# A change to a kernel

A Trainium2 kernel in raw Bass. Each change is traced through the code before it is run; then its result is given, and at the end why.

## The inputs

The reference program's inputs, by name, type and shape:

~~~text
x: float32 [8, 256, 256]
condB_t: float32 [8]
itok_B_34_63: int32 [8]
fside_Bx16xSxS_0: float32 [8, 16, 256, 256]
mask_Bx1xSxS_bk0: bool [8, 1, 256, 256]
L0_cond_W1: float32 [128, 512]
L0_cond_b1: float32 [512]
L0_cond_W2: float32 [512, 512]
L0_cond_b2: float32 [512]
L0_cond_Wsc: float32 [512, 256]
L0_cond_bsc: float32 [256]
L0_cond_Wsh: float32 [512, 256]
L0_cond_bsh: float32 [256]
L0_cond_gamma: float32 [256, 256]
L0_cond_beta: float32 [256, 256]
L0_cond_W_in: float32 [256, 256]
L0_cond_b_in: float32 [256]
L0_cond_W_out: float32 [256, 256]
L0_cond_b_out: float32 [256]
L1_cond_W_ada: float32 [256, 512]
L1_cond_b_ada: float32 [512]
L1_cond_Wq: float32 [256, 256]
L1_cond_bq: float32 [256]
L1_cond_Wk: float32 [256, 256]
L1_cond_bk: float32 [256]
L1_cond_Wv: float32 [256, 256]
L1_cond_bv: float32 [256]
L1_cond_Wo: float32 [256, 256]
L1_cond_bo: float32 [256]
L1_cond_W1: float32 [256, 1024]
L1_cond_b1: float32 [1024]
L1_cond_W2: float32 [1024, 256]
L1_cond_b2: float32 [256]
L1_cond_g2: float32 [256]
L1_cond_beta2: float32 [256]
~~~

## The kernel

This version passes the check below. Parts that the changes do not touch are left out, as marked.

~~~python
from contextlib import ExitStack
# ... lines 2 to 7 stand in the diff
ACT = mybir.ActivationFunctionType
P = 128
B, S, D = 8, 256, 256
H, DH = 16, 16
E = 128
HID = 4 * E
FF = 1024
NC = D // P
NF = FF // P
NH = HID // P
GROUPS, GH = 4, 4
# ... lines 19 to 26 left out
ARC = 3.1415925
# ... lines 28 to 37 stand in the diff
    WAT[_name] = (sum(k * n for _, k, n in WAT.values()), _k, _n)
NW = sum(k * n for _, k, n in WAT.values())
CAT = {}
# ... lines 41 to 47 stand in the diff
    return 8 * chunk + 2 * band + odd, band, chunk, odd
def hold(engine):
    engine.nop(nofuse=True)
class Chain:
    def __init__(self, sem, per, held=False):
        self.sem, self.per, self.held = sem, per, held
    def start(self, b, at=0):
        self.b, self.at = b, at
        return self
    def link(self, engine, instruction):
        self.at += 1
        assert self.at <= self.per
        instruction.then_inc(self.sem, 1)
        engine.wait_ge(self.sem, self.b * self.per + self.at)
        if self.held:
            hold(engine)
def need(engine, sem, value):
    if not isinstance(value, int) or value > 0:
        engine.wait_ge(sem, value)
def build(nc, x_tok, x_feat, cond_t, step_t, fside, mask, gbT, wmain, wcond, vecs, consts, rows, out):
    with ExitStack() as ctx:
        def sb(name, shape, dt=F32):
            return ctx.enter_context(nc.sbuf_tensor(name, shape, dt))
        def psum(name):
            return ctx.enter_context(nc.psum_tensor(name, [P, 512], F32))
# ... lines 73 to 83 stand in the diff
        tsi = sb("tsi", [P, B], I32)
        bns = sb("bns", [P, B, 6])
        bna = sb("bna", [P, B, 2])
        st1 = sb("st1", [P, 2, B])
        mean1 = sb("mean1", [P, B])
        rstd1 = sb("rstd1", [P, B])
# ... lines 90 to 97 left out
        half_sc = sb("half_sc", [P, NC, B])
# ... lines 99 to 111 stand in the diff
        mst = sb("mst", [P, 6])
        mag = sb("mag", [P, 2])
        mst2 = sb("mst2", [P, 2])
        x1 = sb("x1", [P, NC, D])
# ... lines 116 to 123 stand in the diff
        bias = sb("bias", [P, GROUPS, GH, NC * S])
        sneg = sb("sneg", [P, 2, NC, S])
        negmax = sb("negmax", [P, NC, H])
        prob = sb("prob", [P, 2, NC, S])
# ... lines 128 to 134 stand in the diff
        x2b = sb("x2b", [P, NC * D])
        x2n = sb("x2n", [P, NC * D])
        hT = sb("hT", [P, NC, S])
        room = sb("room", [P, B, NC * S])
# ... lines 139 to 145 stand in the diff
                "bs": sb(f"{name}_bs", [P, NC, 6]), "ba": sb(f"{name}_ba", [P, NC, 2])}
        ln2, ln3, ln4 = (newton_buffers(f"ln{i}", n) for i, n in ((2, 1), (3, NC), (4, NC)))
        score = [psum("score0"), psum("score1")]
        trans = [psum("trans0"), psum("trans1")]
        context = psum("context")
        M0, M1, M2 = psum("M0"), psum("M1"), psum("M2")
        def W(name):
            at, k, n = WAT[name]
            return w[:, at:at + k * n].rearrange("p (k n) -> p k n", k=k)
# ... lines 155 to 157 left out
        def col(name, i=0, n=1):
            return vec[:, COLS[name][0] + i:COLS[name][0] + i + n]
        def halves(t):
            return t[:, :].rearrange("p (c n) -> p c n", c=2)
        small_loaded, weights_loaded, cond_loaded, xall_loaded = map(
            sem, ("small_loaded", "weights_loaded", "cond_loaded", "xall_loaded"))
        x_loaded, mask_loaded = sem("x_loaded"), sem("mask_loaded")
        bias_loaded = [sem(f"bias_loaded{g}") for g in range(GROUPS)]
        out_stored = sem("out_stored")
        ident_ready, zeros_ready = sem("ident_ready"), sem("zeros_ready")
# ... lines 168 to 179 stand in the diff
        mst_ready, mst_done, seed2, rs2, wout_done, x1_ready = map(
# ... lines 181 to 188 stand in the diff
        seed4, rs4, x2b_ready, x2n_ready, n2t_done, hT_ready = map(
            sem, ("seed4", "rs4", "x2b_ready", "x2n_ready", "n2t_done", "hT_ready"))
        ff1_done, u_ready, uth_ready, f_ready, ff2_done, out_ready = map(
            sem, ("ff1_done", "u_ready", "uth_ready", "f_ready", "ff2_done", "out_ready"))
        v_apply, v_ln2a, v_ln2b, v_ln3, v_ln4 = (
            Chain(sem(n), k) for n, k in (("v_apply", 4), ("v_ln2a", 2), ("v_ln2b", 4), ("v_ln3", 4), ("v_ln4", 4)))
        p_rs2, p_rs3, p_rs4 = (Chain(sem(n), 6, True) for n in ("p_rs2", "p_rs3", "p_rs4"))
        def mm(pe, o, lhsT, rhs, start=True, stop=True):
            return nc.tensor.matmul(o, lhsT, rhs, start=start, stop=stop)
        block = ctx.enter_context(nc.Block())
        def turns_of_the_loop(engine, turn):
            turn(-1, False, True, False)
            turn(0, True, True, False)
            with engine.Fori(1, B - 1) as b:
                turn(b, True, True, True)
            turn(B - 1, True, False, True)
            turn(B, False, False, True)
        @block.sync
        def _(sp):
            sp.dma_start(vec[:, :], vecs).then_inc(small_loaded, 16)
# ... lines 209 to 235 stand in the diff
            nc.gpsimd.memset(ident[:, :], 0.0).then_inc(zeros_ready, 1)
            nc.gpsimd.memset(mean_of[:, :], 1.0 / P).then_inc(ident_ready, 1)
            nc.gpsimd.memset(vpad[:, :, :, :], 0.0).then_inc(ident_ready, 1)
# ... lines 239 to 241 left out
            def rsqrt(b, chain, t, n, seeded, done):
# ... lines 243 to 247 left out
                for i in range(3):
# ... lines 249 to 252 left out
                    for j in range(n):
                        a = nc.gpsimd.tensor_scalar(t["r"][:, j:j + 1], t["a"][:, j:j + 1], 1.5,
                                                    r[:, j:j + 1], ALU.add, ALU.mult)
                    if i < 2:
# ... lines 257 to 295 stand in the diff
            pe.wait_ge(ident_ready, 3)
            pe.wait_ge(st1_ready, 1)
            mm(pe, M1[:, 0:2 * B], mean_of[:, :], st1[:, :, :]).then_inc(st1_done, 1)
            pe.wait_ge(cond_loaded, 16)
# ... lines 300 to 315 left out
            last.then_inc(w2_done, 1)
            pe.wait_ge(h2_ready, 1)
            for j, name in enumerate(("wsc", "wsh")):
                for m in range(NC):
                    for k in range(NH):
                        at = (j * NC + m) * B
# ... lines 322 to 350 stand in the diff
                for k in range(NC):
                    for i in range(GH):
# ... lines 353 to 357 left out
            def features_out(bank, name, src):
                for m in range(NC):
                    for k in range(NC):
                        last = mm(pe, bank[:, m * S:(m + 1) * S], W(name)[:, k, m * P:(m + 1) * P], src[:, k, :],
                                  k == 0, k == NC - 1)
                return last
            def tokens_out(bank, name, src, add=None):
                for t in range(NC):
                    for k in range(NC):
                        last = mm(pe, bank[:, t * D:(t + 1) * D], src[:, k, t * P:(t + 1) * P], W(name)[:, k, :],
                                  k == 0, k == NC - 1)
                    if add is not None:
                        for c in range(NC):
                            last = nc.tensor.matmul(bank[:, t * D + c * P:t * D + (c + 1) * P],
                                                    add[:, c, t * P:(t + 1) * P], ident[:, :],
                                                    start=False, stop=True, is_transpose=True,
                                                    skip_group_check=True)
                return last
            def turned(bank, src):
                for c in range(NC):
                    for t in range(NC):
                        last = nc.tensor.transpose(bank[:, c * S + t * P:c * S + (t + 1) * P],
                                                   src[:, t * D + c * P:t * D + (c + 1) * P], ident[:, :])
                return last
# ... lines 382 to 394 left out
            def filler(b, s, pre, post, att):
                if s == 1 and att:
                    need(pe, out_ready, b - 1)
                    pe.wait_ge(xaT_ready, 2 * b + 2)
# ... lines 399 to 405 stand in the diff
                    for c in range(NC):
                        for t in range(NC):
                            last = nc.tensor.transpose(
# ... lines 409 to 459 stand in the diff
                        scores(b, s)
                    if s == 1 and post:
                        values(b - 1, GROUPS - 1)
                    if att and s % 4 == 1 and s > 1:
                        values(b, s // 4 - 1)
                    filler(b, s, pre, post, att)
                    if s == 0:
                        if post:
                            turn_probs(b - 1, 15)
                    elif att:
                        turn_probs(b, s - 1)
            turns_of_the_loop(pe, turn)
        @block.scalar
        def _(act):
# ... lines 474 to 481 left out
            def exps(b, n):
# ... lines 483 to 491 left out
                last.then_inc(exp_done, 1)
# ... lines 493 to 518 stand in the diff
                    for i in range(2):
                        m = 2 * j + i
                        nc.scalar.activation(uT[:, m, :], bank[:, i * S:(i + 1) * S], ACT.Identity,
                                             bias=col("ff1", m)).then_inc(u_ready, 1)
# ... lines 523 to 559 stand in the diff
        def _(dve):
# ... lines 561 to 608 left out
            v.tensor_scalar(var1[:, :], var1[:, :], EPS, None, ALU.add).then_inc(var1_ready, 1)
            dve.wait_ge(h1t_ready, 1)
            silu(h1t[:, :, :], h1[:, :, :]).then_inc(h1s_ready, 1)
            dve.wait_ge(wada_done, 1)
# ... lines 613 to 620 stand in the diff
            v.reciprocal(rstd1[:, :], rstd1[:, :])
            dve.wait_ge(weights_loaded, 48)
            v.tensor_scalar(W("ff2"), W("ff2"), 0.5, None, ALU.mult)
            dve.wait_ge(wsc_done, 1)
            plus_col(half_sc[:, :, :], small(M0, 0, NC), "bsc", NC)
# ... lines 626 to 633 stand in the diff
                dve.wait_ge(bias_ready, 16 * b + n + 1)
# ... lines 635 to 642 left out
                last.then_inc(smax_done, 1)
# ... lines 644 to 658 stand in the diff
            def silu_out(b, k):
                dve.wait_ge(tanh_ready, 2 * b + 1 + k)
                if k == 0:
# ... lines 662 to 668 stand in the diff
                                            ALU.arith_shift_right))
                v.tensor_scalar(t["s"][:, :], t["h"][:, :], -1.0, SEED, ALU.mult, ALU.add).then_inc(seeded, 1)
# ... lines 671 to 681 left out
            def token_norm(o, x, t):
                for i in range(NC):
                    last = v.tensor_scalar(o[:, i * D:(i + 1) * D], x[:, i, :], t["ba"][:, i, 0:1],
                                           t["r"][:, i:i + 1], ALU.subtract, ALU.mult)
                return last
            def before(b, s, pre, post, att):
                if s == 0 and post:
                    dve.wait_ge(exp_done, 16 * b)
                    v.reciprocal(rinv[:, :, :], rsum[:, :, :]).then_inc(rinv_ready, 1)
                    dve.wait_ge(rinv_ready, b)
                    need(dve, r_done, b - 1)
# ... lines 693 to 748 stand in the diff
                    hold(dve)
                    c.link(dve, v.bn_aggr(ln2["ba"][:, 0, :], mst[:, :]))
                    v.tensor_copy(mag[:, 0:1], ln2["ba"][:, 0, 0:1])
# ... lines 752 to 758 stand in the diff
                    c.link(dve, v.scalar_tensor_tensor(out=ln2["a"][:, :], in0=mst2[:, 0:1], scalar=mst2[:, 0:1],
# ... lines 760 to 775 stand in the diff
                        softmax_max(b, s)
                    before(b, s, pre, post, att)
# ... lines 778 to 784 stand in the diff
def kernel(**inputs):
# ... lines 786 to 796 left out
    consts = np.zeros((P, NCST), np.float32)
    consts[:, C_F0] = np.concatenate([f0, f0])
# ... lines 799 to 806 stand in the diff
    l0, l1 = "L0_cond_", "L1_cond_"
    arrays = {
# ... lines 809 to 817 left out
        "wcond": np.concatenate([rows_of(a[n]) for n in (
# ... lines 819 to 827 stand in the diff
# ... lines 828 to 836 left out
~~~

## The check

Each version is built for the chip and then run in the instruction-level simulator with its race detector on. The run must end, and the outputs must be finite and agree with the reference within bounds. A version can fail by a data race, a semaphore race, a deadlock, NaN or inf, wrong values, a read of memory that it has not written, or a refusal by the build. The simulator fills memory that was never written with NaN and refuses most reads of bytes that still belong to an earlier tile. The race detector takes semaphore waits and drains, with what follows from them, as order. Queue order serves between TensorE's matmuls and transposes, except in the row-tile case below; on another engine it does not order a compute instruction's write after an earlier compute instruction's read, whatever the distance. It also counts as data races, when nothing orders them, two engines on one PSUM bank and 32-partition quadrant, reads included; two matmuls from different row tiles of one tiling mode into one bank and quadrant; and two Pool instructions in which different Q7 cores both read or both write the same 16 partitions, the cores being counted from each operand's start partition. A wait on an engine's compute instruction covers its earlier compute instructions. Most reads of SBUF or PSUM bytes last written under another tensor's name are refused, padding included.

## Change 1, to the kernel above

~~~diff
--- before.py
+++ after.py
@@ -2,6 +2,7 @@
 import concourse.bass as bass
 from concourse import mybir
 F32 = mybir.dt.float32
+F32R = mybir.dt.float32r
 I32 = mybir.dt.int32
 U8 = mybir.dt.uint8
 ALU = mybir.AluOpType
@@ -28,10 +29,10 @@
 SEED = 1597463007.0
 COLS = {}
 for _name, _n in (("b1", NH), ("b2", NH), ("bsc", NC), ("bsh", NC), ("b_in", NC), ("ada", 2 * NC),
-                  ("bq", NC), ("bk", NC), ("ff1", NF), ("g2", NC), ("beta2", NC)):
+                  ("bq", NC), ("bk", NC), ("bv", NC), ("bo", NC), ("ff1", NF), ("g2", NC), ("beta2", NC)):
     COLS[_name] = (sum(n for _, n in COLS.values()), _n)
 NCOL = sum(n for _, n in COLS.values())
-C_F0, C_T0, C_O0, C_F1, C_EVEN, C_ODD, NCST = range(7)
+C_F0, C_T0, C_O0, C_F1, NCST = range(5)
 WAT = {}
 for _name, _k, _n in (("in", NC, D), ("out", NC, D), ("q", NC, D), ("k", NC, D), ("v", NC, D),
                       ("o", NC, D), ("ff1", NC, FF), ("ff2", NF, D)):
@@ -41,7 +42,17 @@
 for _name, _k, _n in (("w1", 1, HID), ("w2", NH, HID), ("wsc", NH, D), ("wsh", NH, D), ("wada", NC, 2 * D)):
     CAT[_name] = (sum(k * n for _, k, n in CAT.values()), _k, _n)
 NCW = sum(k * n for _, k, n in CAT.values())
-R_OUT, R_V, R_O, R_FF2 = range(4)
+R_OUT, R_FF2, NROW = range(3)
+HI, LO = range(2)
+STACK = ((HI, LO, HI), (HI, HI, LO))
+KROWS = 3 * DH
+ACT_MOVES = (2, 5, 8, 11, 14)
+def moved(b, n):
+    if isinstance(n, int) and n < 0:
+        b, n = b - 1, n + 16
+    by_act = n in ACT_MOVES
+    each = len(ACT_MOVES) if by_act else 16 - len(ACT_MOVES)
+    return by_act, b * each + sum((m in ACT_MOVES) == by_act for m in range(n + 1))
 def head_at(n):
     g, band = divmod(n, GH)
     chunk, odd = divmod(g, 2)
@@ -73,11 +84,10 @@
         def sem(name):
             return ctx.enter_context(nc.semaphore(name))
         w = sb("w", [P, NW])
-        cw = sb("cw", [P, NCW])
         gb = sb("gb", [P, 2, NC * S])
         vec = sb("vec", [P, NCOL])
         cst = sb("cst", [P, NCST])
-        brow = sb("brow", [P, 4, D])
+        brow = sb("brow", [P, NROW, D])
         ident = sb("ident", [P, P])
         mean_of = sb("mean_of", [P, P])
         tb = sb("tb", [P, B])
@@ -99,13 +109,14 @@
         half_sh = sb("half_sh", [P, NC, B])
         ada = sb("ada", [P, 2 * NC, B])
         bq4 = sb("bq4", [P, NC])
-        bkp = sb("bkp", [P, 2, NC])
+        bov = sb("bov", [P, NC])
         xt = sb("xt", [P, NC * D])
         xf = sb("xf", [P, NC * S])
         xb = sb("xb", [P, NC * D])
-        lna = sb("lna", [P, NC * S])
-        lnz = sb("lnz", [P, NC * S])
-        lny = sb("lny", [P, NC * S])
+        lnw = sb("lnw", [P, 2, NC * S])
+        lna, lny = lnw[:, 0, :], lnw[:, 1, :]
+        qk_full = lnw
+        qk_part = sb("qk_part", [P, 2, 2, NC * S], F32R)
         lnt = sb("lnt", [P, NC * S])
         hin = sb("hin", [P, NC * S])
         mid = sb("mid", [P, NC * S])
@@ -116,8 +127,8 @@
         xn = sb("xn", [P, NC * D])
         xaT = sb("xaT", [P, NC, S])
         xres = sb("xres", [P, NC, S])
-        qT = sb("qT", [P, NC, S])
-        kT = sb("kT", [P, 2, NC, S])
+        stack = sb("stack", [64, 2, H, S], F32R)
+        parts = nc.dram_tensor("parts", [2, 2, P, NC * S], F32R).ap()
         vpad = sb("vpad", [P, NC, H, 2 * DH])
         m8 = sb("m8", [P, NC * S], U8)
         maskneg = sb("maskneg", [P, NC * S])
@@ -128,7 +139,10 @@
         rsum = sb("rsum", [P, NC, H])
         rinv = sb("rinv", [P, NC, H])
         rinvx = sb("rinvx", [P, NC, H, DH])
-        probT = sb("probT", [P, 2 * GH, NC * S])
+        room2 = sb("room2", [P, 2 * GH * NC * S + NF * S])
+        probT = room2[:, 0:2 * GH * NC * S].rearrange("p (n s) -> p n s", n=2 * GH)
+        fT = room2[:, 2 * GH * NC * S:].rearrange("p (m s) -> p m s", m=NF)
+        cw = room2
         rbc = sb("rbc", [P, NC * S])
         ctxT = sb("ctxT", [P, NC, S])
         x2 = sb("x2", [P, NC, D])
@@ -139,7 +153,6 @@
         uT = room[:, 0:NF // 2, :].rearrange("p a (m n) -> p (a m) n", m=2)
         uth = room[:, NF // 2:NF, :].rearrange("p a (m n) -> p (a m) n", m=2)
         xall = room
-        fT = sb("fT", [P, NF, S])
         outt = sb("outt", [P, NC * D])
         def newton_buffers(name, n):
             return {k: sb(f"{name}_{k}", [P, n], I32 if k in ("h", "s") else F32) for k in "vhsnar"} | {
@@ -168,12 +181,12 @@
         st1_ready, st1_done, var1_ready, std1_ready, angle_ready, emb_ready, embt_ready, embs_ready = map(
             sem, ("st1_ready", "st1_done", "var1_ready", "std1_ready", "angle_ready", "emb_ready",
                   "embt_ready", "embs_ready"))
-        w1_done, h1_ready, h1t_ready, h1s_ready, w2_done, h2_ready, wsc_done, wada_done, setup_ready = map(
+        w1_done, h1_ready, h1t_ready, h1s_ready, w2_done, h2_ready, wsc_done, wada_done, bov_done, setup_ready = map(
             sem, ("w1_done", "h1_ready", "h1t_ready", "h1s_ready", "w2_done", "h2_ready", "wsc_done",
-                  "wada_done", "setup_ready"))
+                  "wada_done", "bov_done", "setup_ready"))
         v_setup = Chain(sem("v_setup"), 64)
-        bias_ready, qk_done, smax_done, exp_done, tr_done, pt_done = map(
-            sem, ("bias_ready", "qk_done", "smax_done", "exp_done", "tr_done", "pt_done"))
+        bias_ready, qk_done, smax_done, exp_done, tr_done, pt_dve, pt_act = map(
+            sem, ("bias_ready", "qk_done", "smax_done", "exp_done", "tr_done", "pt_dve", "pt_act"))
         pv_done = sem("pv_done")
         xb_ready, y_ready, tanh_ready, hin_ready, win_done, mid_ready = map(
             sem, ("xb_ready", "y_ready", "tanh_ready", "hin_ready", "win_done", "mid_ready"))
@@ -181,8 +194,10 @@
             sem, ("mst_ready", "mst_done", "seed2", "rs2", "wout_done", "x1_ready"))
         seed3, rs3, xn_ready, nt_done, xaT_ready, xres_ready = map(
             sem, ("seed3", "rs3", "xn_ready", "nt_done", "xaT_ready", "xres_ready"))
-        q_done, k_done, v_done, qk_ready, v_ready = map(
-            sem, ("q_done", "k_done", "v_done", "qk_ready", "v_ready"))
+        q_done, k_done, v_done, full_ready, hi_ready, lo_ready, parts_stored, stack_loaded0, stack_loaded1, v_ready = map(
+            sem, ("q_done", "k_done", "v_done", "full_ready", "hi_ready", "lo_ready", "parts_stored",
+                  "stack_loaded0", "stack_loaded1", "v_ready"))
+        stack_loaded = (stack_loaded0, stack_loaded1)
         mask_ready, mask_read = sem("mask_ready"), sem("mask_read")
         rinv_ready, rinvx_ready, r_done, r_ready, ctx_ready, wo_done, x2_ready = map(
             sem, ("rinv_ready", "rinvx_ready", "r_done", "r_ready", "ctx_ready", "wo_done", "x2_ready"))
@@ -209,27 +224,66 @@
             sp.dma_start(cst[:, :], consts).then_inc(small_loaded, 16)
             sp.dma_start(tb[:, :], cond_t.partition_broadcast(P)).then_inc(small_loaded, 16)
             sp.dma_start(tsi[:, :], step_t.partition_broadcast(P)).then_inc(small_loaded, 16)
-            sp.dma_start(cw[:, :], wcond).then_inc(cond_loaded, 16)
+            sp.dma_start(cw[:, 0:NCW], wcond).then_inc(cond_loaded, 16)
             sp.dma_start(xall[:, :, :], x_feat.rearrange("b p n -> p b n")).then_inc(xall_loaded, 16)
             sp.dma_start(gb[:, :, :], gbT).then_inc(weights_loaded, 16)
             sp.dma_start(brow[:, :, :], rows.partition_broadcast(P)).then_inc(weights_loaded, 16)
             sp.dma_start(w[:, :], wmain).then_inc(weights_loaded, 16)
-            def turn(b, att, pre, post):
+            def load_x(b):
+                need(sp, xb_ready, b)
+                need(sp, v_apply.sem, 4 * b - 3)
+                hold(sp)
+                sp.dma_start(xf[:, :], x_feat[b, :, :]).then_inc(x_loaded, 16)
+                sp.dma_start(xt[:, :], x_tok[b, :, :]).then_inc(x_loaded, 16)
+            def load_bias(b, g):
+                need(sp, smax_done, 16 * (b - 1) + GH * (g + 1))
+                hold(sp)
+                sp.dma_start(bias[:, g, :, :], fside[b, g, :, :]).then_inc(bias_loaded[g], 16)
+            def restack(b, c):
+                for i in range(2):
+                    for j, part in enumerate(STACK[i]):
+                        sp.dma_start(
+                            stack[DH * j:DH * (j + 1), i, 8 * c:8 * c + 8, :].bitcast(F32),
+                            parts[i, part, :, c * S:(c + 1) * S].rearrange("(h d) s -> d h s", d=DH).bitcast(F32))\
+                          .then_inc(stack_loaded[c], 16)
+            def turn(b, att, pre, post, more_x=True):
                 if pre:
-                    need(sp, xb_ready, b + 1)
-                    need(sp, v_apply.sem, 4 * b + 1)
-                    sp.dma_start(xt[:, :], x_tok[b + 1, :, :]).then_inc(x_loaded, 16)
-                    sp.dma_start(xf[:, :], x_feat[b + 1, :, :]).then_inc(x_loaded, 16)
                     need(sp, mask_ready, b + 1)
+                    hold(sp)
                     sp.dma_start(m8[:, :], mask[b + 1, :, :]).then_inc(mask_loaded, 16)
-                for g in range(GROUPS):
-                    if post and g == GROUPS - 1:
-                        sp.wait_ge(out_ready, b)
-                        sp.dma_start(out[b - 1, :, :], outt[:, :]).then_inc(out_stored, 16)
-                    if pre:
-                        need(sp, smax_done, 16 * b + GH * (g + 1))
-                        sp.dma_start(bias[:, g, :, :], fside[b + 1, g, :, :]).then_inc(bias_loaded[g], 16)
-            turns_of_the_loop(sp, turn)
+                    load_bias(b + 1, 0)
+                    load_bias(b + 1, 1)
+                if more_x and pre:
+                    load_x(b + 2)
+                if pre:
+                    load_bias(b + 1, 2)
+                    for i in range(2):
+                        sp.wait_ge(hi_ready, 2 * b + 3 + i)
+                        sp.wait_ge(lo_ready, 2 * b + 3 + i)
+                        hold(sp)
+                        sp.dma_start(parts[i, :, :, :].rearrange("a p n -> p a n").bitcast(F32),
+                                     qk_part[:, i, :, :].bitcast(F32)).then_inc(parts_stored, 16)
+                    sp.wait_ge(parts_stored, 32 * b + 64)
+                    need(sp, qk_done, 16 * b + 8)
+                    hold(sp)
+                    restack(b + 1, 0)
+                if post:
+                    sp.wait_ge(out_ready, b)
+                    hold(sp)
+                    sp.dma_start(out[b - 1, :, :], outt[:, :]).then_inc(out_stored, 16)
+                if pre:
+                    load_bias(b + 1, 3)
+                    need(sp, qk_done, 16 * b + 16)
+                    hold(sp)
+                    restack(b + 1, 1)
+            load_x(0)
+            turn(-1, False, True, False)
+            turn(0, True, True, False)
+            with sp.Fori(1, B - 2) as b:
+                turn(b, True, True, True)
+            turn(B - 2, True, True, True, False)
+            turn(B - 1, True, False, True)
+            turn(B, False, False, True)
             sp.wait_ge(out_stored, 16 * B)
         @block.gpsimd
         def _(pool):
@@ -257,39 +311,43 @@
                         c.link(pool, a)
                     r = t["r"][:, :]
                 a.then_inc(done, 1)
-            def mask_group(b, g):
-                pool.wait_ge(bias_loaded[g], 16 * b + 16)
-                for i in range(GH):
+            def mask_heads(b, g, heads):
+                if 0 in heads:
+                    pool.wait_ge(bias_loaded[g], 16 * b + 16)
+                for i in heads:
                     nc.gpsimd.tensor_tensor(bias[:, g, i, :], bias[:, g, i, :], maskneg[:, :],
                                             ALU.add).then_inc(bias_ready, 1)
             pool.wait_ge(weights_loaded, 48)
             def turn(b, att, pre, post):
-                if att:
-                    mask_group(b, GROUPS - 1)
                 if pre:
                     need(pool, x1_ready, b + 1)
                     pool.wait_ge(x_loaded, 32 * b + 64)
                     nc.gpsimd.tensor_tensor(halves(xb), halves(xt),
                                             brow[:, R_OUT, :].unsqueeze(1).to_broadcast([P, NC, D]),
                                             ALU.add).then_inc(xb_ready, 1)
+                if att:
+                    mask_heads(b, 3, (0, 1))
+                if pre:
+                    rsqrt(b + 1, p_rs2, ln2, 1, seed2, rs2)
+                if att:
+                    mask_heads(b, 3, (2,))
                 if post:
                     rsqrt(b - 1, p_rs4, ln4, NC, seed4, rs4)
-                    pool.wait_ge(x2_ready, b)
                     need(pool, out_ready, b - 1)
                     nc.gpsimd.tensor_tensor(halves(x2b), x2[:, :, :],
                                             brow[:, R_FF2, :].unsqueeze(1).to_broadcast([P, NC, D]),
                                             ALU.add).then_inc(x2b_ready, 1)
+                if att:
+                    mask_heads(b, 3, (3,))
                 if pre:
-                    rsqrt(b + 1, p_rs2, ln2, 1, seed2, rs2)
+                    rsqrt(b + 1, p_rs3, ln3, NC, seed3, rs3)
                     pool.wait_ge(mask_loaded, 16 * b + 32)
                     need(pool, bias_ready, 16 * (b + 1))
                     hold(pool)
                     nc.gpsimd.tensor_scalar(maskneg[:, :], m8[:, :], MASKED, None, ALU.mult).then_inc(mask_ready, 1)
                     pool.wait_ge(mask_ready, b + 2)
-                    mask_group(b + 1, 0)
-                    rsqrt(b + 1, p_rs3, ln3, NC, seed3, rs3)
-                    mask_group(b + 1, 1)
-                    mask_group(b + 1, 2)
+                    for g in range(3):
+                        mask_heads(b + 1, g, range(GH))
             turns_of_the_loop(pool, turn)
         @block.tensor
         def _(pe):
@@ -322,29 +380,38 @@
                         last = mm(pe, M0[:, at:at + B], CW(name)[:, k, m * P:(m + 1) * P], h2[:, k, :],
                                   k == 0, k == NH - 1)
             last.then_inc(wsc_done, 1)
+            pe.wait_ge(weights_loaded, 48)
+            pe.wait_ge(small_loaded, 64)
+            for m in range(NC):
+                for k in range(NC):
+                    last = mm(pe, M1[:, m:m + 1], W("o")[:, k, m * P:(m + 1) * P],
+                              col("bv", k), k == 0, k == NC - 1)
+            last.then_inc(bov_done, 1)
             pe.wait_ge(setup_ready, 1)
             def scores(b, n):
                 h, band, c, odd = head_at(n)
-                rows_ = slice(32 * band, 32 * band + 32)
-                pe.wait_ge(qk_ready, 6 * b + 6)
-                if n < 2:
-                    need(pe, smax_done, 16 * b + n - 1)
-                else:
-                    pe.wait_ge(smax_done, 16 * b + n - 1)
+                if n % 8 == 0:
+                    pe.wait_ge(stack_loaded[c], 96 * b + 96)
+                need(pe, smax_done, 16 * b + n - 1)
                 for t in range(NC):
-                    last = mm(pe, score[n % 2][:, t * S:(t + 1) * S], qT[rows_, c, t * P:(t + 1) * P],
-                              kT[rows_, odd, c, :])
+                    last = mm(pe, score[n % 2][:, t * S:(t + 1) * S], stack[0:KROWS, 0, h, t * P:(t + 1) * P],
+                              stack[0:KROWS, 1, h, :])
                 last.then_inc(qk_done, 1)
+            def turned_out(b, n):
+                by_act, count = moved(b, n)
+                need(pe, pt_act if by_act else pt_dve, count)
             def turn_probs(b, n):
                 pe.wait_ge(exp_done, 16 * b + n + 1)
-                need(pe, pt_done, 16 * b + n - 1)
+                turned_out(b, n - 2)
                 for k in range(NC):
                     for t in range(NC):
                         last = nc.tensor.transpose(trans[n % 2][:, k * S + t * P:k * S + (t + 1) * P],
                                                    prob[:, n % 2, t, k * P:(k + 1) * P], ident[:, :])
                 last.then_inc(tr_done, 1)
             def values(b, g):
-                pe.wait_ge(pt_done, 16 * b + GH * (g + 1))
+                for n in range(GH * g, GH * (g + 1)):
+                    if n + 1 == GH * (g + 1) or moved(0, n)[0] != moved(0, GH * g + GH - 1)[0]:
+                        turned_out(b, n)
                 pe.wait_ge(v_ready, b + 1)
                 if g == 0:
                     need(pe, ctx_ready, b)
@@ -399,7 +466,7 @@
                     tokens_out(M1, "v", xaT).then_inc(v_done, 1)
                 if s == 1 and post:
                     if att:
-                        pe.wait_ge(qk_ready, 6 * b + 6)
+                        pe.wait_ge(full_ready, 4 * b + 4)
                     else:
                         pe.wait_ge(u_ready, 8 * b - 8)
                     pe.wait_ge(rinvx_ready, b)
@@ -409,51 +476,51 @@
                                 M2[:, c * S + t * P:c * S + (t + 1) * P],
                                 rinvx[:, t, 8 * c:8 * c + 8, :].rearrange("p h d -> p (h d)"), ident[:, :])
                     last.then_inc(r_done, 1)
+                if s == 2 and pre:
+                    pe.wait_ge(hin_ready, 2 * b + 3)
+                    need(pe, full_ready, 4 * b + 2)
+                    features_out(M0, "in", halves(hin)).then_inc(win_done, 1)
                 if s == 3 and post:
                     pe.wait_ge(ctx_ready, b)
                     if att:
                         pe.wait_ge(v_ready, b + 1)
                     else:
                         pe.wait_ge(out_ready, b - 1)
-                    pe.wait_ge(xres_ready, b)
+                    pe.wait_ge(xres_ready, 2 * b)
                     tokens_out(M1, "o", ctxT, xres).then_inc(wo_done, 1)
-                if s == 4 and pre:
-                    pe.wait_ge(hin_ready, 2 * b + 3)
-                    need(pe, qk_ready, 6 * b + 6)
-                    features_out(M0, "in", halves(hin)).then_inc(win_done, 1)
-                if s == 5 and post:
+                if s == 3 and pre:
+                    pe.wait_ge(mst_ready, b + 2)
+                    pe.wait_ge(mid_ready, 2 * b + 4)
+                    mm(pe, M0[:, 0:2], mean_of[:, :], mag[:, :]).then_inc(mst_done, 1)
+                if s == 6 and post:
                     pe.wait_ge(x2n_ready, b)
                     pe.wait_ge(r_ready, b)
                     turned(M2, x2n).then_inc(n2t_done, 1)
                 if s == 6 and pre:
-                    pe.wait_ge(mst_ready, b + 2)
-                    pe.wait_ge(mid_ready, 2 * b + 4)
-                    mm(pe, M0[:, 0:2], mean_of[:, :], mag[:, :]).then_inc(mst_done, 1)
-                if s in (6, 7, 8, 9) and post:
-                    j = s - 6
+                    pe.wait_ge(hin_ready, 2 * b + 4)
+                    pe.wait_ge(v_ln2b.sem, 4 * b + 5)
+                    tokens_out(M0, "out", halves(hin)).then_inc(wout_done, 1)
+                if s == 9 and pre:
+                    pe.wait_ge(xn_ready, b + 2)
+                    turned(M0, xn).then_inc(nt_done, 1)
+                if s in (7, 8, 9, 10) and post:
+                    j = s - 7
                     if j == 0:
                         pe.wait_ge(x2_ready, b)
                     if j >= 2:
                         pe.wait_ge(u_ready, 8 * b - 8 + 2 * (j - 1))
                     ff1(b, j, (M1, M2)[j % 2])
-                if s == 8 and pre:
-                    pe.wait_ge(hin_ready, 2 * b + 4)
-                    pe.wait_ge(v_ln2b.sem, 4 * b + 5)
-                    tokens_out(M0, "out", halves(hin)).then_inc(wout_done, 1)
+                if s == 10 and pre:
+                    pe.wait_ge(xaT_ready, 2 * b + 4)
+                    features_out(M0, "q", xaT).then_inc(q_done, 1)
                 if s == 11 and pre:
-                    pe.wait_ge(xn_ready, b + 2)
-                    turned(M0, xn).then_inc(nt_done, 1)
-                if s == 11 and post:
+                    need(pe, u_ready, 8 * b)
+                    features_out(M2, "k", xaT).then_inc(k_done, 1)
+                if s == 12 and post:
                     pe.wait_ge(f_ready, 4 * b)
                     ff2(b, 0)
-                if s == 12 and post:
+                if s == 13 and post:
                     ff2(b, 1).then_inc(ff2_done, 1)
-                if s == 13 and pre:
-                    pe.wait_ge(xaT_ready, 2 * b + 4)
-                    features_out(M0, "q", xaT).then_inc(q_done, 1)
-                if s == 14 and pre:
-                    need(pe, u_ready, 8 * b)
-                    features_out(M2, "k", xaT).then_inc(k_done, 1)
             def turn(b, att, pre, post):
                 for s in range(16):
                     if att:
@@ -493,26 +560,55 @@
             def tanh_of(b, k):
                 act.wait_ge(y_ready, 2 * b + 3 + k)
                 need(act, hin_ready, 2 * b + 2 + k)
-                nc.scalar.activation(lnt[:, :], lny[:, :], ACT.Tanh).then_inc(tanh_ready, 1)
+                nc.scalar.activation(lnt[:, :], lny, ACT.Tanh).then_inc(tanh_ready, 1)
             def filler(b, s, pre, post, att):
+                if s == 0 and pre:
+                    tanh_of(b, 0)
                 if s == 1 and post:
                     act.wait_ge(r_done, b)
                     need(act, ctx_ready, b - 1)
                     nc.scalar.activation(rbc[:, :], M2[:, :], ACT.Copy).then_inc(r_ready, 1)
+                if s == 1 and att:
+                    act.wait_ge(v_done, b + 1)
+                    need(act, pv_done, 4 * b)
+                    for odd in range(2):
+                        src = M1[:, :].rearrange("p (t h o d) -> p t h o d", t=NC, o=2, d=DH)
+                        dst = vpad[:, :, :, odd * DH:(odd + 1) * DH].rearrange("p t (h o) d -> p t h o d", o=2)
+                        last = nc.scalar.activation(dst[:, :, :, odd, :], src[:, :, :, odd, :], ACT.Copy)
+                    last.then_inc(v_ready, 1)
                 if s == 2 and pre:
-                    tanh_of(b, 0)
-                if s == 4 and pre:
                     act.wait_ge(win_done, b + 2)
                     for m in range(NC):
                         nc.scalar.activation(mid[:, m * S:(m + 1) * S], M0[:, m * S:(m + 1) * S], ACT.Identity,
                                              bias=col("b_in", m)).then_inc(mid_ready, 1)
-                if s == 5 and post:
+                if s == 3 and post:
+                    act.wait_ge(wo_done, b)
+                    need(act, x2b_ready, b - 1)
+                    nc.scalar.activation(x2[:, :, :], halves(M1), ACT.Copy).then_inc(x2_ready, 1)
+                if s == 4 and att:
+                    act.wait_ge(xaT_ready, 2 * b + 2)
+                    need(act, wo_done, b)
+                    for c in range(NC):
+                        nc.scalar.activation(xres[:, c, :], xaT[:, c, :], ACT.Identity,
+                                             bias=bov[:, c:c + 1]).then_inc(xres_ready, 1)
+                if s == 5 and pre:
+                    tanh_of(b, 1)
+                if s == 6 and post:
                     act.wait_ge(n2t_done, b)
                     for c in range(NC):
                         nc.scalar.activation(hT[:, c, :], M2[:, c * S:(c + 1) * S], ACT.Identity,
                                              bias=col("beta2", c), scale=col("g2", c)).then_inc(hT_ready, 1)
-                if s in (6, 7, 8, 9) and post:
-                    j = s - 6
+                if s == 9 and pre:
+                    act.wait_ge(nt_done, b + 2)
+                    if att:
+                        act.wait_ge(v_done, b + 1)
+                        act.wait_ge(xres_ready, 2 * b + 2)
+                    for c in range(NC):
+                        at = ada[:, NC + c, bass.ds(b + 1, 1)]
+                        nc.scalar.activation(xaT[:, c, :], M0[:, c * S:(c + 1) * S], ACT.Identity,
+                                             bias=at, scale=ada[:, c, bass.ds(b + 1, 1)]).then_inc(xaT_ready, 1)
+                if s in (7, 8, 9, 10) and post:
+                    j = s - 7
                     act.wait_ge(ff1_done, 4 * b - 4 + j + 1)
                     bank = (M1, M2)[j % 2]
                     need(act, f_ready, 4 * (b - 1))
@@ -523,37 +619,28 @@
                     act.wait_ge(u_ready, 8 * b - 8 + 2 * (j + 1))
                     nc.scalar.activation(uth[:, 2 * j:2 * j + 2, :], uT[:, 2 * j:2 * j + 2, :], ACT.Tanh,
                                          scale=0.5 * 1.702).then_inc(uth_ready, 1)
-                if s == 7 and pre:
-                    tanh_of(b, 1)
-                if s == 11 and pre:
-                    act.wait_ge(nt_done, b + 2)
-                    if att:
-                        act.wait_ge(v_done, b + 1)
-                        act.wait_ge(xres_ready, b + 1)
+                if s in (10, 11) and pre:
+                    i = s - 10
+                    act.wait_ge((q_done, k_done)[i], b + 2)
+                    act.wait_ge(hin_ready, 2 * b + 4)
                     for c in range(NC):
-                        at = ada[:, NC + c, bass.ds(b + 1, 1)]
-                        nc.scalar.activation(xaT[:, c, :], M0[:, c * S:(c + 1) * S], ACT.Identity,
-                                             bias=at, scale=ada[:, c, bass.ds(b + 1, 1)]).then_inc(xaT_ready, 1)
-                if s == 15 and pre:
-                    need(act, qk_done, 16 * (b + 1))
-                    act.wait_ge(q_done, b + 2)
-                    for c in range(NC):
-                        nc.scalar.activation(qT[:, c, :], M0[:, c * S:(c + 1) * S], ACT.Identity,
-                                             bias=bq4[:, c:c + 1], scale=DH ** -0.5).then_inc(qk_ready, 1)
-                    act.wait_ge(k_done, b + 2)
-                    for c in range(NC):
-                        for odd in range(2):
-                            nc.scalar.activation(kT[:, odd, c, :], M2[:, c * S:(c + 1) * S], ACT.Identity,
-                                                 bias=bkp[:, odd, c:c + 1],
-                                                 scale=cst[:, C_EVEN + odd:C_EVEN + odd + 1]).then_inc(qk_ready, 1)
+                        nc.scalar.activation(qk_full[:, i, c * S:(c + 1) * S], (M0, M2)[i][:, c * S:(c + 1) * S],
+                                             ACT.Identity, bias=bq4[:, c:c + 1] if i == 0 else col("bk", c),
+                                             scale=DH ** -0.5 if i == 0 else 1.0).then_inc(full_ready, 1)
+                    act.wait_ge(full_ready, 4 * b + 6 + 2 * i)
+                    need(act, parts_stored, 32 * (b + 1))
+                    nc.scalar.activation(qk_part[:, i, HI, :], qk_full[:, i, :], ACT.Copy).then_inc(hi_ready, 1)
+            def move(b, n):
+                act.wait_ge(tr_done, 16 * b + n + 1)
+                need(act, pv_done, 4 * b + n // GH - 1)
+                nc.scalar.activation(probT[:, n % 8, :], trans[n % 2][:, :], ACT.Copy).then_inc(pt_act, 1)
             def turn(b, att, pre, post):
                 for s in range(16):
-                    if s == 15:
-                        filler(b, s, pre, post, att)
                     if att:
                         exps(b, s)
-                    if s != 15:
-                        filler(b, s, pre, post, att)
+                    if att and s - 1 in ACT_MOVES:
+                        move(b, s - 1)
+                    filler(b, s, pre, post, att)
             act.wait_ge(setup_ready, 1)
             turns_of_the_loop(act, turn)
         @block.vector
@@ -613,8 +700,6 @@
             c.link(dve, plus_col(ada[:, :, :], small(M2, 0, 2 * NC), "ada", 2 * NC))
             v.tensor_scalar(ada[:, 0:NC, :], ada[:, 0:NC, :], 1.0, None, ALU.add)
             v.tensor_scalar(bq4[:, :], col("bq", 0, NC), DH ** -0.5, None, ALU.mult)
-            for odd in range(2):
-                v.tensor_scalar(bkp[:, odd, :], col("bk", 0, NC), cst[:, C_EVEN + odd:C_EVEN + odd + 1], None, ALU.mult)
             dve.wait_ge(w2_done, 1)
             plus_col(h2[:, :, :], small(M1, 0, NH), "b2", NH).then_inc(h2_ready, 1)
             dve.wait_ge(std1_ready, 1)
@@ -626,8 +711,9 @@
             c.link(dve, plus_col(half_sh[:, :, :], small(M0, NC, NC), "bsh", NC))
             v.tensor_scalar(half_sc[:, :, :], half_sc[:, :, :], 0.5, None, ALU.mult)
             c.link(dve, v.tensor_scalar(half_sh[:, :, :], half_sh[:, :, :], 0.5, None, ALU.mult))
-            c.link(dve, v.tensor_copy(st1[:, 0, :], half_sh[:, 0, :]))
-            v.tensor_copy(st1[:, 0, :], half_sh[:, 0, :]).then_inc(setup_ready, 1)
+            dve.wait_ge(bov_done, 1)
+            v.tensor_tensor(bov[:, :], M1[:, 0:NC], col("bo", 0, NC), ALU.add)\
+             .then_inc(setup_ready, 1)
             def softmax_max(b, n):
                 h = head_at(n)[0]
                 dve.wait_ge(qk_done, 16 * b + n + 1)
@@ -644,15 +730,17 @@
             def probs_out(b, n):
                 dve.wait_ge(tr_done, 16 * b + n + 1)
                 need(dve, pv_done, 4 * b + n // GH - 1)
-                v.tensor_copy(probT[:, n % 8, :], trans[n % 2][:, :]).then_inc(pt_done, 1)
+                v.tensor_copy(probT[:, n % 8, :], trans[n % 2][:, :]).then_inc(pt_dve, 1)
             def apply(b, k, src, mean, rstd):
                 c = v_apply.start(b, 2 * k)
-                c.link(dve, v.scalar_tensor_tensor(out=lna[:, :], in0=src, scalar=mean, in1=gb[:, 0, :],
+                if k == 0:
+                    need(dve, hi_ready, 2 * b)
+                c.link(dve, v.scalar_tensor_tensor(out=lna, in0=src, scalar=mean, in1=gb[:, 0, :],
                                                    op0=ALU.subtract, op1=ALU.mult))
-                c.link(dve, v.scalar_tensor_tensor(out=lnz[:, :], in0=lna[:, :], scalar=rstd, in1=gb[:, 1, :],
+                c.link(dve, v.scalar_tensor_tensor(out=lna, in0=lna, scalar=rstd, in1=gb[:, 1, :],
                                                    op0=ALU.mult, op1=ALU.add))
                 for m in range(NC):
-                    last = v.tensor_scalar(lny[:, m * S:(m + 1) * S], lnz[:, m * S:(m + 1) * S],
+                    last = v.tensor_scalar(lny[:, m * S:(m + 1) * S], lna[:, m * S:(m + 1) * S],
                                            half_sc[:, m, bass.ds(b, 1)], half_sh[:, m, bass.ds(b, 1)],
                                            ALU.mult, ALU.add)
                 last.then_inc(y_ready, 1)
@@ -662,7 +750,7 @@
                     need(dve, wout_done, b)
                 else:
                     dve.wait_ge(win_done, b + 1)
-                v.scalar_tensor_tensor(out=hin[:, :], in0=lnt[:, :], scalar=1.0, in1=lny[:, :],
+                v.scalar_tensor_tensor(out=hin[:, :], in0=lnt[:, :], scalar=1.0, in1=lny,
                                        op0=ALU.add, op1=ALU.mult).then_inc(hin_ready, 1)
             def seed(b, c, t, seeded):
                 c.link(dve, v.tensor_scalar(t["h"][:, :], t["v"][:, :].bitcast(I32), 1, None,
@@ -693,56 +781,35 @@
                     v.tensor_copy(rinvx[:, :, :, :], rinv[:, :, :].unsqueeze(3).to_broadcast([P, NC, H, DH]))\
                      .then_inc(rinvx_ready, 1)
                 if s == 1 and pre:
-                    dve.wait_ge(x_loaded, 32 * b + 64)
-                    apply(b + 1, 0, xf[:, :], mean1[:, bass.ds(b + 1, 1)], rstd1[:, bass.ds(b + 1, 1)])
+                    silu_out(b + 1, 0)
                 if s == 2 and post:
                     dve.wait_ge(pv_done, 4 * b)
                     dve.wait_ge(r_ready, b)
                     v.tensor_tensor(ctxT[:, :, :], halves(context), halves(rbc), ALU.mult).then_inc(ctx_ready, 1)
                 if s == 4 and post:
-                    dve.wait_ge(wo_done, b)
-                    need(dve, x2b_ready, b - 1)
-                    v.tensor_tensor(x2[:, :, :], halves(M1), brow[:, R_O, :].unsqueeze(1).to_broadcast([P, NC, D]),
-                                    ALU.add).then_inc(x2_ready, 1)
                     dve.wait_ge(x2_ready, b)
                     token_stats(b - 1, v_ln4, ln4, x2, seed4)
-                if s == 4 and att:
-                    dve.wait_ge(xaT_ready, 2 * b + 2)
-                    v.tensor_copy(xres[:, :, :], xaT[:, :, :]).then_inc(xres_ready, 1)
-                if s == 5 and post:
-                    dve.wait_ge(rs4, b)
-                    token_norm(x2n, x2, ln4).then_inc(x2n_ready, 1)
-                if s == 7 and pre:
+                if s == 5 and pre:
                     dve.wait_ge(rs2, b + 2)
                     apply(b + 1, 1, mid[:, :], mst2[:, 0:1], ln2["r"][:, 0:1])
-                if s == 9 and pre:
+                if s == 6 and pre:
+                    silu_out(b + 1, 1)
+                if s == 7 and pre:
                     dve.wait_ge(wout_done, b + 2)
                     dve.wait_ge(xb_ready, b + 2)
                     v.tensor_tensor(x1[:, :, :], halves(M0), halves(xb), ALU.add).then_inc(x1_ready, 1)
                     dve.wait_ge(x1_ready, b + 2)
                     token_stats(b + 1, v_ln3, ln3, x1, seed3)
-                if s == 10 and pre:
-                    dve.wait_ge(rs3, b + 2)
-                    token_norm(xn, x1, ln3).then_inc(xn_ready, 1)
-                if s == 13 and post:
+                if s == 14 and post:
                     dve.wait_ge(ff2_done, b)
                     dve.wait_ge(x2b_ready, b)
                     need(dve, out_stored, 16 * (b - 1))
                     v.tensor_tensor(outt[:, :], M1[:, :], x2b[:, :], ALU.add).then_inc(out_ready, 1)
             def after(b, s, pre, post, att):
-                if s == 1 and att:
-                    dve.wait_ge(v_done, b + 1)
-                    need(dve, pv_done, 4 * b)
-                    for odd in range(2):
-                        src = M1[:, :].rearrange("p (t h o d) -> p t h o d", t=NC, o=2, d=DH)[:, :, :, odd, :]
-                        dst = vpad[:, :, :, odd * DH:(odd + 1) * DH].rearrange("p t (h o) d -> p t h o d", o=2)
-                        bv = brow[:, R_V, :].rearrange("p (h o d) -> p h o d", o=2, d=DH)[:, :, odd, :]
-                        for t in range(NC):
-                            last = v.tensor_tensor(dst[:, t, :, odd, :], src[:, t, :, :], bv, ALU.add)
-                    last.then_inc(v_ready, 1)
+                if s == 0 and pre:
+                    dve.wait_ge(x_loaded, 32 * b + 64)
+                    apply(b + 1, 0, xf[:, :], mean1[:, bass.ds(b + 1, 1)], rstd1[:, bass.ds(b + 1, 1)])
                 if s == 2 and pre:
-                    silu_out(b + 1, 0)
-                if s == 5 and pre:
                     c = v_ln2a.start(b + 1)
                     dve.wait_ge(mid_ready, 2 * b + 4)
                     c.link(dve, v.bn_stats(mst[:, :], mid[:, :]))
@@ -752,7 +819,7 @@
                     v.scalar_tensor_tensor(out=mag[:, 1:2], in0=ln2["ba"][:, 0, 0:1], scalar=ln2["ba"][:, 0, 0:1],
                                            in1=ln2["ba"][:, 0, 1:2], op0=ALU.mult, op1=ALU.add)\
                      .then_inc(mst_ready, 1)
-                if s == 6 and pre:
+                if s == 3 and pre:
                     c = v_ln2b.start(b + 1)
                     dve.wait_ge(mst_done, b + 2)
                     c.link(dve, v.tensor_copy(mst2[:, :], M0[:, 0:2]))
@@ -760,16 +827,26 @@
                                                        in1=mst2[:, 1:2], op0=ALU.mult, op1=ALU.subtract))
                     c.link(dve, v.tensor_scalar(ln2["v"][:, :], ln2["a"][:, :], -1.0, EPS, ALU.mult, ALU.add))
                     seed(b + 1, c, ln2, seed2)
-                if s == 7 and pre:
-                    silu_out(b + 1, 1)
-                if s in (7, 8, 9, 10) and post:
-                    j = s - 7
+                if s == 5 and post:
+                    dve.wait_ge(rs4, b)
+                    token_norm(x2n, x2, ln4).then_inc(x2n_ready, 1)
+                if s == 8 and pre:
+                    dve.wait_ge(rs3, b + 2)
+                    token_norm(xn, x1, ln3).then_inc(xn_ready, 1)
+                if s in (8, 9, 10, 11) and post:
+                    j = s - 8
                     dve.wait_ge(uth_ready, 4 * b - 4 + j + 1)
                     if j == 0:
                         need(dve, ff2_done, b - 1)
                     v.scalar_tensor_tensor(out=fT[:, 2 * j:2 * j + 2, :], in0=uth[:, 2 * j:2 * j + 2, :],
                                            scalar=1.0, in1=uT[:, 2 * j:2 * j + 2, :], op0=ALU.add,
                                            op1=ALU.mult).then_inc(f_ready, 1)
+                if s in (11, 12) and pre:
+                    i = s - 11
+                    dve.wait_ge(hi_ready, 2 * b + 3 + i)
+                    need(dve, parts_stored, 32 * (b + 1))
+                    v.tensor_tensor(qk_part[:, i, LO, :], qk_full[:, i, :], qk_part[:, i, HI, :].bitcast(F32),
+                                    ALU.subtract).then_inc(lo_ready, 1)
             def turn(b, att, pre, post):
                 for s in range(16):
                     if att:
@@ -778,7 +855,7 @@
                     if s == 0:
                         if post:
                             probs_out(b - 1, 15)
-                    elif att:
+                    elif att and s - 1 not in ACT_MOVES:
                         probs_out(b, s - 1)
                     after(b, s, pre, post, att)
             turns_of_the_loop(dve, turn)
@@ -799,8 +876,6 @@
     consts[half0:, C_T0] = 0.25
     consts[half0:, C_O0] = TURN / 4
     consts[:, C_F1] = f1
-    consts[:, C_EVEN] = np.arange(P) // DH % 2 == 0
-    consts[:, C_ODD] = np.arange(P) // DH % 2 == 1
     x = a["x"]
     order = [head_at(n)[0] for n in range(H)]
     fside = a["fside_Bx16xSxS_0"][:, order].reshape(B, GROUPS, GH, NC, P, S).transpose(0, 1, 4, 2, 3, 5)
@@ -819,9 +894,9 @@
             l0 + "W1", l0 + "W2", l0 + "Wsc", l0 + "Wsh", l1 + "W_ada")], 1),
         "vecs": np.concatenate([columns(a[n]) for n in (
             l0 + "b1", l0 + "b2", l0 + "bsc", l0 + "bsh", l0 + "b_in", l1 + "b_ada", l1 + "bq", l1 + "bk",
-            l1 + "b1", l1 + "g2", l1 + "beta2")], 1),
+            l1 + "bv", l1 + "bo", l1 + "b1", l1 + "g2", l1 + "beta2")], 1),
         "consts": consts,
-        "rows": np.stack([a[l0 + "b_out"], a[l1 + "bv"], a[l1 + "bo"], a[l1 + "b2"]]),
+        "rows": np.stack([a[l0 + "b_out"], a[l1 + "b2"]]),
     }
     nc = bacc.Bacc("TRN2", target_bir_lowering=False, num_devices=1)
     args, fed = [], {}
~~~

### Trace

1. The hunks in order.
- Constants: `F32R`; columns `bv`, `bo`; `C_EVEN`/`C_ODD` dropped; `NROW` = 2; `STACK`, `KROWS` = 48, `ACT_MOVES`, `moved`.
- Buffers: `cw` now aliases `room2` (with `probT`, `fT`); `bov`; `lnw` holds `lna`, `lny`, `qk_full`; `qk_part`, `stack` [64,2,16,256] and DRAM `parts` in F32R; `qT`, `kT`, `lnz`, `bkp` gone.
- Semaphores: `bov_done`, `pt_dve`, `pt_act`, `full_ready`, `hi_ready`, `lo_ready`, `parts_stored`, `stack_loaded0/1`.
- SP: `load_x` a turn earlier, stores to `parts`, `restack`, own loop.
- Pool: `mask_heads` split; `pool.wait_ge(x2_ready, b)` removed.
- PE: `bov` matmuls into M1; `scores` read `stack`; `turned_out`; fillers moved.
- ACT: takes over `vpad`, `x2`, `xres`, five prob moves, `qk_full`, HI part.
- DVE: `bov`, in-place `apply`, LO part, steps moved.
- Host: packing follows.

2. SBUF per partition, in KiB: `w` 28 (6·512+2048+2048 = 7168 words), `gb` 4, `brow` 2, `ident`/`mean_of` 1, `xt`/`xf`/`xb` 6, `lnw` 4, `qk_part` 8, `lnt`/`hin`/`mid` 6, `x1`/`xn`/`xaT`/`xres` 8, `stack` 32, `vpad` 4, masks 2.5, `bias` 32, `sneg`/`prob` 8, `rinvx` 2, `room2` 24, seven 2 KiB tiles 14, `room` 16. The sum is about 201.5. Growth: +8 +32 +24 +4 against removed `cw` 22 (NCW = 5632), `probT` 16, `fT` 8, `qT`/`kT` 6, ln tiles 6, `brow` 2: net about +8. The Trainium skill, SBUF page, gives about 208 usable; with the small tiles counted too, more than 3 KiB remain. NCW 5632 fits in `room2`'s 6144.

3. `moved`. DVE moves 11 heads per batch, ACT 5. `moved(b,-2)` becomes head 14 of b-1: ACT, count 5b. `moved(b,-1)` is head 15: DVE, 11b. For b=0 both are 0 and `need` skips. `values` g=0 waits on n=2 (ACT, 5b+1) and n=3 (DVE, 11b+3). g=2 waits on 8 and 11 by the condition? `moved(0,11)` is ACT, so n=9, 10 (DVE) and 11 are waited; 8 precedes 11 on ACT. g=3 waits on 14 and 15. All four heads are covered each time.

4. SP counts. `x_loaded`: load_x(0) gives 32, and turn b issues load_x(b+2), so batch n ends at 32n+32; consumers wait `32*b+64` for batch b+1. Can two batches be in flight? `load_x(n)` needs `xb_ready` ≥ n and `v_apply` ≥ 4n-3, both produced after waiting for batch n-1's load. `parts_stored` grows 32 per turn and SP waits for 32b+64 before `restack`. `stack_loaded[c]` grows 6·16 = 96, matching `96*b+96`. The next store to `parts` needs `hi_ready` ≥ 2b+5, from ACT s=10 of turn b+1, behind exps(b+1,10), behind scores that waited on both `stack_loaded`. Heads 0–7 have chunk 0 (n = 0..7), so `qk_done` 16b+8 frees that half of `stack`.

5. The removed Pool wait on `x2_ready`. `rsqrt(b-1, p_rs4, ..., seed4, rs4)` precedes the add and takes `seed4`, which DVE raises after `dve.wait_ge(x2_ready, b)`. The wait inside `rsqrt` is left out; the name `seeded` points to it. ACT's overwrite of `x2` has `need(act, x2b_ready, b - 1)`; DVE's `token_norm(x2n, x2)` of the earlier turn leads through `n2t_done`, which ACT waited on at s=6.

6. `lnw` shared. ACT writes `qk_full[:, i]` after `hin_ready` ≥ 2b+4, the silu_out of k=1, which covers earlier DVE accesses; ACT's own tanh read of `lny` is covered via `tanh_ready`. In the next turn `apply(b+1, 0)` writes `lna` after `need(dve, hi_ready, 2*(b+1))`, covering ACT's HI copies. But DVE itself read `qk_full[:, 0]` and `[:, 1]` at s=11, 12 of the previous turn for LO. Is that read ordered before the DVE write to `lna` at s=0 after? Queue order does not count. In turn b≥0 DVE runs `softmax_max(b,0)`, waiting `qk_done` 16b+1, behind `stack_loaded0`, behind `parts_stored`, behind SP's `lo_ready` ≥ 2b+2 for both i. The chain closes it.

7. In-place `apply`: the first write is linked, then the second in place is linked, then `lny` is written. The next apply's write of `lna` after the `tensor_scalar` reads: k=1 follows silu_out k=0, which waits `tanh_ready`, behind `y_ready`. Closed. The write of `lny` at k=1 after silu_out(0)'s read: `rs2` follows `mst_done`, `win_done`, `hin_ready`. Closed as well.

8. Turn -1 order on DVE: after s=0 apply, before s=1 silu_out, waiting tanh from ACT s=0, which waits `y_ready` 1. No cycle. PE s=2 `need(full_ready, 4b+2)`: M0 was last read by the q copies, counts 4b+1..4b+2 in the previous turn (total there 4(b-1)+6). Left-out filler lines 400–404 do the v projection only as printed. M0 at s=3: `mid_ready` 2b+4. At s=6: `v_ln2b` link. At s=9: `xn_ready` follows `x1_ready`. At s=10: `xaT_ready`. M2 at s=11: `u_ready` 8b. PE s=1 M2: `full_ready` 4b+4 covers the k copies.

9. M1. ACT reads it at s=1 (`v_ready`), PE writes at s=3 after that wait; ACT reads at s=3, ff1 j=0 waits `x2_ready`. ff2 waits `f_ready` 4b, behind `u_ready`. Setup: the `bov` matmuls write M1 after h2's read? PE waited `h2_ready`, which is that read. DVE's read raises `setup_ready`, which PE waits on. `xres`: written in turn b s=4 after `wo_done` ≥ b, read in turn b+1 with `xres_ready` ≥ 2b+2. Counts agree.

10. The setup ending. The old code linked a dummy copy before signalling. Now `setup_ready` sits on the last DVE instruction, and a wait on it covers earlier ones for PE and ACT. DVE itself: `half_sh` is linked, covering `half_sc`, `rstd1`. `bov` is read only by ACT. `probT`/`fT` overwrite `cw` after `wsc_done` and `wada_done`, both awaited by DVE before `setup_ready`. Same tensor name, no refusal.

11. ACT `vpad` write: `pv_done` 4b; PE values(b-1,3) comes at s=1 before the filler. The HI write waits `parts_stored` 32(b+1), which follows `lo_ready`, covering DVE's read of HI. ACT `move(b,n)` at s=n+1 waits `tr_done`; PE issues turn_probs(b,n) at s=n+1 after its filler. At s=3 the PE filler needs `mst_ready`, from ACT s=2 and DVE s=2; at s=9, `xn_ready` from DVE after s=8 and Pool rs3; at s=12, `f_ready` from DVE after s=11, needing `tr_done` for head 10, issued at s=11; at s=6, `hin_ready` from DVE before s=6, whose softmax needs scores(6), issued first. DVE s=6 needs tanh from ACT s=5; no cycle appears. Pool's `mask_heads(b,3)` needs load_bias(b,3), which SP issues after `out_ready` of the prior turn; reachable.

12. F32R legality. The DMAs bitcast both sides to F32, avoiding the cast that the Trainium skill, DMA page, confines to GpSimd. The matmul has K=48 from partition 0, so all scores share one row tile. The build-time rule on producers of float32r operands: the Trainium skill does not say; `stack` is written through an F32 view. HI·HI+LO·HI+HI·LO keeps accuracy. The algebra holds: probabilities sum to one, so bv passes through Wo into `bov`.

13. No race, cycle or count error was found on the printed lines. The riskiest new access is DVE's write of `lna` after its own LO read, closed by `sp.wait_ge(lo_ready, 2 * b + 3 + i)` through `stack_loaded`. The remaining risk is a build refusal over F32R, or a race in left-out lines. The forecast is a pass, with moderate confidence.

Verdict before the run: it passes the check (chance of passing: 57 in 100).

### Result

The version passed the check.

## Why change 1 passed

A near version failed with a data race:

~~~text
PsumBankConflict: PSUM bank conflict (core 0): DVE READ(M0) and the earlier PE WRITE(M0) both use PSUM bank 5, partitions 0-31, and nothing orders them: the earlier instruction is PE instruction #49 and engine DVE is only synchronized with PE instructions through #45.
Prior Instruction I-702 :  PE Matmult out=[dt.float32@M0_set+65:[[512, 128], [1, 1]]] in=[dt.float32@vec_set+23:[[38, 128], [1, 1]], dt.float32@w_set+2944:[[7168, 128], [1, 128]]] start_tensor_calc=False stop_tensor_calc=True tile_size=(128, 128) tile_position=(0, 0)  update:S[bov_done]++1
[cut]
~~~

From that version to this one (the hunks that bear on the fault; 3 others are left out):

~~~diff
--- before.py
+++ after.py
@@ -378,5 +385,5 @@
             for m in range(NC):
                 for k in range(NC):
-                    last = mm(pe, M0[:, 4 * NC * B + m:4 * NC * B + m + 1], W("o")[:, k, m * P:(m + 1) * P],
+                    last = mm(pe, M1[:, m:m + 1], W("o")[:, k, m * P:(m + 1) * P],
                               col("bv", k), k == 0, k == NC - 1)
             last.then_inc(bov_done, 1)
@@ -706,5 +713,5 @@
             c.link(dve, v.tensor_scalar(half_sh[:, :, :], half_sh[:, :, :], 0.5, None, ALU.mult))
             dve.wait_ge(bov_done, 1)
-            v.tensor_tensor(bov[:, :], M0[:, 4 * NC * B:4 * NC * B + NC], col("bo", 0, NC), ALU.add)\
+            v.tensor_tensor(bov[:, :], M1[:, 0:NC], col("bo", 0, NC), ALU.add)\
              .then_inc(setup_ready, 1)
             def softmax_max(b, n):
~~~

The new `bov` matmuls run on TensorE right after `last.then_inc(wsc_done, 1)`, with waits only on `weights_loaded` and `small_loaded`. At that moment DVE, released by `wsc_done`, reads `small(M0, 0, NC)` and `small(M0, NC, NC)` for `half_sc` and `half_sh`.

The near version wrote `bov` into `M0[:, 4 * NC * B + m:...]`, columns 64 and 65. The message's `M0_set+65` with `update:S[bov_done]++1` is the m=1, k=1 matmul, PE #49; #45 is the one carrying `wsc_done`, and the four `bov` matmuls follow it. The DVE reader is cut from the message; it is likely one of those two `plus_col` reads, since the read for `bov` stands behind `dve.wait_ge(bov_done, 1)`. The columns are disjoint, but the check counts two engines on one bank and quadrant as a race, and the Trainium skill, PSUM page, reports the same collision on the chip for disjoint columns.

This version writes `M1[:, m:m + 1]`. DVE's read of M1, `plus_col(h2[:, :, :], small(M1, 0, NH), "b2", NH).then_inc(h2_ready, 1)`, is covered by `pe.wait_ge(h2_ready, 1)` before the wsc matmuls. The read into `bov` waits on `bov_done`, and PE's next M1 write stands behind `pe.wait_ge(setup_ready, 1)`. A chip run is not run.

The trace in hindsight. Step 9 decided it: `bov` in M1 is closed by `h2_ready` and `setup_ready`. Step 13 ranked `lna` riskiest; the near run shows the bank choice was the live risk.

Step 3 holds: its "g=2 waits on 8 and 11 by the condition?" is a question, and its answer is right, since 8 and 11 are both in `ACT_MOVES` and the waits are on 9, 10, 11. Step 2's "net about +8" holds too: removed are 22+16+8+6+6+2 = 60 against 8+32+24+4 = 68 added.

Step 8 is false in "Left-out filler lines 400–404 do the v projection only as printed": those lines stand in the diff and hold the guard `if s == 1 and post:` with its waits, while the v projection ends on line 399; its M0 argument does not depend on them. Steps 2 and 5 rested on left-out lines. The pass settles the F32R build doubt and the simulator's race doubt.

To carry over. When a new matmul is placed in a PSUM bank during setup, list every other engine's reads of that bank that may still be running, even at other columns, and find the wait that covers them.
